# A change to a kernel

A Trainium2 kernel in raw Bass. Each change is traced through the code before it is run; then its result is given, and at the end why.

## The inputs

From the reference program:

~~~python
kernel_name = 'mk_gnn_preln_d4_gnn_r16_606a63'
~~~

The reference program's inputs, by name, type and shape:

~~~text
x: float32 [3125, 64]
src: int32 [100000]
dst: int32 [100000]
edge_type_8: int32 [100000]
edge_weight: float32 [100000]
edge_weight_n2: float32 [100000]
L0_gnn_W: float32 [64, 64]
L0_gnn_b: float32 [64]
L0_gnn_deg_coeff: float32 [2]
L0_gnn_coeff_param: float32 [3]
L0_gnn_scale_param: float32 [1]
L1_gnn_W_self: float32 [64, 64]
L1_gnn_b_self: float32 [64]
L1_gnn_W: float32 [8, 64, 64]
L1_gnn_att_src: float32 [8, 64]
L1_gnn_att_dst: float32 [8, 64]
L1_gnn_bias: float32 [8, 64]
L2_gnn_We1: float32 [128, 128]
L2_gnn_be1: float32 [128]
L2_gnn_We2: float32 [128, 1]
L2_gnn_be2: float32 [1]
L2_gnn_Wn1: float32 [192, 128]
L2_gnn_bn1: float32 [128]
L2_gnn_Wn2: float32 [128, 64]
L2_gnn_bn2: float32 [64]
L3_gnn_W_l: float32 [64, 256]
L3_gnn_b_l: float32 [256]
L3_gnn_W_r: float32 [64, 256]
L3_gnn_b_r: float32 [256]
L3_gnn_att: float32 [4, 64]
L3_gnn_bias_gat: float32 [64]
L3_gnn_gamma1: float32 [64]
L3_gnn_beta1: float32 [64]
L3_gnn_W1: float32 [64, 256]
L3_gnn_b1: float32 [256]
L3_gnn_W2: float32 [256, 64]
L3_gnn_b2: float32 [64]
L3_gnn_gamma2: float32 [64]
L3_gnn_beta2: float32 [64]
~~~

## The kernel

This version passes the check below. Parts that the changes do not touch are left out, as marked.

~~~python
from contextlib import ExitStack
import concourse.bass as bass
from concourse import mybir
ALU = mybir.AluOpType
ACT = mybir.ActivationFunctionType
AX = mybir.AxisListType
F32 = mybir.dt.float32
I32 = mybir.dt.int32
BF16 = mybir.dt.bfloat16
P = 128
N = 3125
NT = 25
NP = P * NT
NV = N // NT
E = 100000
K = 8
T = 784
EP = P * T
EL = E - (P - 1) * T
NG = T // K
# ... lines 21 to 33 left out
W = 7 * K
GW, NW = W // K, T // W
PB = 112
PIECES = T // PB
FULL = (PIECES - 1) * PB
TILES = NT + PIECES
ROWS = TILES * P
CELLS = ROWS * NP
# ... lines 42 to 54 left out
AREA = 27780
class Tally:
    def __init__(self, engine):
        self.engine, self.count = engine, {}
    def done(self, instruction, semaphore):
        self.count[semaphore.name] = self.count.get(semaphore.name, 0) + 1
        instruction.then_inc(semaphore, 1)
        self.engine.wait_ge(semaphore, self.count[semaphore.name])
class Beats:
    def __init__(self, engine, semaphore, each):
        self.engine, self.semaphore, self.each, self.g, self.k = engine, semaphore, each, 0, each
# ... lines 66 to 71 left out
    def wait(self, back=0):
        value = self.g * self.each + (self.k - back)
        if not isinstance(value, int) or value > 0:
            self.engine.wait_ge(self.semaphore, value)
    def done(self, instruction):
        self.add(instruction)
        self.wait()
def passes(engine, body):
    for h in range(2):
        body(0, h, True)
    with engine.Fori(1, LOOPS) as i:
        for h in range(2):
            body(i, h, False)
def quads(engine, body, apart=0):
    for g in range(6):
        body(g, g % 4, (g // 4, g // 2))
    with engine.Fori(0, (NG - 6 - apart) // 4) as i:
        for u in range(4):
            body(i * 4 + (6 + u), (6 + u) % 4, (i + (6 + u) // 4, i * 2 + (6 + u) // 2))
    for g in range(NG - apart, NG):
        body(g, g % 4, (g // 4, g // 2))
def windows(engine, body):
# ... lines 94 to 99 stand in the diff
    with engine.Fori(2, UNITS // 2) as i:
        for h in range(2):
            body(i * 2 + h, h)
def gnn_program(nc, x, src, dst, etype, adj_v, deg_v, w0, b0, deg_coeff, coeff_param, scale_param,
                w_self, b_self, w_rel, a_src, a_dst, bias_rel, we1, be1, we2, be2, wn1, bn1, wn2, bn2,
                w_l, b_l, w_r, b_r, att, bias_gat, gamma1, beta1, w_f1, b_f1, w_f2, b_f2, gamma2, beta2,
                out):
    with ExitStack() as ctx:
        def sb(name, shape, dt=F32):
            return ctx.enter_context(nc.sbuf_tensor(name, shape, dt))
        def sem(name):
            return ctx.enter_context(nc.semaphore(name))
# ... lines 112 to 118 stand in the diff
        rows1, rows2, rows3 = dram("rows1", [NP, 2 * R]), dram("rows2", [NP, HID]), dram("rows3", [NP, W3])
        spill1, spill3 = dram("spill1", [EP, D]), dram("spill3", [EP, HD])
        state1, state2, state3 = (
            dram(f"state{n}", [EP + 1 + P, width]) for n, width in ((1, D), (2, 2 * D), (3, D)))
        betas = dram("betas", [EP + 1, 2 * R])
        meta = sb("meta", [P, NG, M_W], I32)
        ring = sb("ring", [P, GW, M_W], I32)
        base_sb = sb("base", [P, NP // 4])
        base = base_sb[:, 0:T]
# ... lines 128 to 137 left out
        dst0, piece_dst, due = sb("dst0", [P, 1], I32), sb("piece_dst", [P, PIECES], I32), sb("due", [1, P], I32)
# ... lines 139 to 151 left out
        ident, lower, upper, ones, valid = (sb(n, [P, P]) for n in ("ident", "lower", "upper", "ones", "valid"))
# ... lines 153 to 162 left out
        sc = sb("sc", [P, 16])
# ... lines 164 to 174 left out
        arena = sb("arena", [P, AREA])
        psum = ctx.enter_context(nc.psum_tensor("psum", [P, 8, 512], F32))
        def area(at, *shape):
            n = 1
            for s in shape:
                n *= s
            assert at + n <= AREA
            v = arena[:, at:at + n]
            if len(shape) == 2:
                v = v.rearrange("p (a b) -> p a b", b=shape[1])
            if len(shape) == 3:
                v = v.rearrange("p (a b c) -> p a b c", b=shape[1], c=shape[2])
            return v
# ... lines 188 to 191 left out
        def bank(b, n=1):
            return psum[:, b:b + n, :].rearrange("p a b -> p (a b)")
# ... lines 194 to 203 left out
        def over(ap, *shape):
            return ap.to_broadcast(list(shape))
        dext = area(0, T + 2)
        ints = arena[:, 800:800 + T + 2].bitcast(I32)
        srci = arena[:, 1600:1600 + T].bitcast(I32)
        typei = arena[:, 2400:2400 + T].bitcast(I32)
        tmpa, tmpb, srcf = area(3200, T), area(4000, T + 1), area(4800, T)
        pn, im = area(22200, T), area(23000, T)
        hot_p = arena[:, 23800:23800 + 2 * K * P // 2].bitcast(BF16).rearrange("p (a c) -> p a c", c=P)
        hot_i = arena[:, 24900:24900 + 2 * K * NT // 2].bitcast(BF16).rearrange("p (a c) -> p a c", c=NT)
        words0 = arena[:, 26200:26200 + NG * 2 * K].bitcast(I32).rearrange("p (g w) -> p g w", w=2 * K)
        due_late = arena[0:1, 25200:25200 + GW * P].bitcast(I32).rearrange("o (u p) -> o u p", p=P)
        words0f = area(26200, NG, 2 * K)
        def blocks(at):
            return arena[0:PB, at:at + PIECES * P].rearrange("a (b p) -> a b p", p=P)
        dst_b, src_b = (arena[:, at:at + PIECES * P].bitcast(I32) for at in (5600, 6496))
# ... lines 220 to 228 stand in the diff
        wh = area(18496, NT, D)
        wh_unit = area(20096, TILES, D)
        squares = area(0, NP)[0:D, :]
        unit_squares = area(22200, TILES, D)
        hn_all = hn[:, :, :].rearrange("p i c -> p (i c)")
        piece_rows = hn_all[:, 0:PIECES * P].rearrange("p (w a c) -> p w a c", a=2, c=D)
        total0 = agg[:, :, :].rearrange("p i c -> p (i c)")
        g1, ds = quad(25200, D), area(12600, T, 2 * R)
# ... lines 237 to 249 left out
        picks = arena[:, 6300:6300 + 2 * 4 * P // 2].bitcast(BF16).rearrange("p (h k n) -> p h k n", k=4, n=P)
# ... lines 251 to 284 left out
        added = [sem(f"added{u}") for u in range(GW)]
# ... lines 286 to 292 left out
        padded, zeroed, consts = sem("padded"), sem("zeroed"), sem("consts")
# ... lines 294 to 299 left out
        mixed_a, taken_a = sem("mixed_a"), sem("taken_a")
        staged_m, hidden, hidden_up, lifted_m, turned_m = sem("staged_m"), sem("hidden"), sem("hidden_up"), sem("lifted_m"), sem("turned_m")
        flags_read = sem("flags_read")
        BACKWARD = (1, 3, 7, 9)
# ... lines 304 to 311 stand in the diff
            sem(n) for n in ("similar", "signs", "bent", "weighted", "work0", "summed0", "sums_taken"))
        made1, filled1, weights_set = sem("made1"), sem("filled1"), sem("weights_set")
        split1, spread1, hot1, sifting, picked1 = (sem(n) for n in ("split1", "spread1", "hot1", "sifting", "picked1"))
        apart1 = sem("apart1")
# ... lines 316 to 323 left out
        ZEROS = 7 + 2 * NW
        def need(engine, semaphore, value):
            if not isinstance(value, int) or value > 0:
                engine.wait_ge(semaphore, value)
        def groups_at(s):
            return (NG - s + 3) // 4
        def after(n, s):
            return {1: 0, "2": 1, "3a": 2, 3: 3}[n] * groups_at(s) - (0 if n == 1 else 1)
        def last1(g):
            return isinstance(g, int) and g >= NG - 4
        def past(n, s):
            return {"1a": 0, "2": 1, "3a": 2}[n] * groups_at(s)
        def late(j, n):
            return not isinstance(j, int) or j >= n
# ... lines 338 to 351 left out
        def batches_ahead(engine, prepare, body, early=False, finish=None):
# ... lines 353 to 367 left out
        def group_rows(table, g, groups=1):
# ... lines 369 to 371 left out
        def clear(engine, table, count, width, semaphore):
            engine.dma_start(table.rearrange("p (n w) -> p n w", w=width),
                             over(zero[:, 0:width].unsqueeze(1), P, count, width)).then_inc(semaphore, 16)
        def clear_columns(engine, table, at, columns, parts, semaphore):
            engine.dma_start(table[0:EP, :].rearrange(by_edge, t=T)[:, bass.ds(at, columns), :].rearrange("p t c -> p (t c)").rearrange("p (n w) -> p n w", n=parts),
                             over(zero[:, 0:columns * table.shape[1] // parts].unsqueeze(1), P, parts, columns * table.shape[1] // parts)).then_inc(semaphore, 16)
        def block_load(engine, tile, array):
            whole = FULL * P
            engine.dma_start(tile[0:PB, 0:(PIECES - 1) * P].rearrange(by_block, p=P),
                             array[0:whole].rearrange("(b a p) -> a b p", a=PB, p=P)).then_inc(blocks_in, 16)
        def last_block_load(engine, tile, array):
            whole, rest = FULL * P, E // P - FULL
            for lo, hi in ((0, 96), (96, rest)):
                engine.dma_start(tile[lo:hi, (PIECES - 1) * P:PIECES * P],
                                 array[whole + lo * P:whole + hi * P].rearrange("(a p) -> a p", p=P)).then_inc(blocks_in, 16)
            engine.dma_start(tile[rest:rest + 1, (PIECES - 1) * P:(PIECES - 1) * P + E % P], array[whole + rest * P:E].unsqueeze(0)).then_inc(blocks_in, 16)
        block = ctx.enter_context(nc.Block())
        @block.sync
        def _(sp):
# ... lines 391 to 395 left out
            with nc.allow_non_contiguous_dma(reason="the last edge of each early window"):
                sp.dma_start(ends_w[0:1, :], dst[W * P - 1:EARLY * W * P:W * P].unsqueeze(0)).then_inc(ends_in, 16)
            def edge_load(tile, array):
                for lo, hi in ((0, SPREAD), (SPREAD, P - 1)):
                    sp.dma_start(tile[lo:hi, 0:T], array[lo * T:hi * T].rearrange("(p t) -> p t", t=T)).then_inc(edges_in, 16)
                sp.dma_start(tile[P - 1:P, 0:EL], array[EP - T:E].unsqueeze(0)).then_inc(edges_in, 16)
# ... lines 402 to 429 left out
            for w in range(4):
                sp.wait_ge(added[GW - 1], w * 16 * K + 16 * K)
                clear_window(w)
            sp.wait_ge(due_set, 1)
            for at, tile in enumerate(ORDER):
# ... lines 435 to 442 left out
                elif tile < NT:
                    last = sp.value_load(due[0:1, tile * 5 + 4:tile * 5 + 5], min_val=16 * K, max_val=NW * 16 * K)
                else:
                    last = (tile - NT + 1) * (PB // W) * 16 * K
                if tile not in LATE:
                    for u in range(GW):
                        sp.wait_ge(added[u], last)
# ... lines 450 to 461 left out
            sp.dma_start(ds, put1[0:EP, :].rearrange(by_edge, t=T)).then_inc(ds_in, 16)
            def spill1a(g, s, use):
                sp.wait_ge(got[s], use * 16 * K + 16 * K)
# ... lines 465 to 515 left out
            sp.wait_ge(scored, NG)
            quads(sp, load3c)
            sp.wait_ge(result_set, 1)
            for lo, hi in ((0, SPREAD), (SPREAD, NV)):
                sp.dma_start(out.rearrange(by_node, i=NT)[lo:hi, :, :], xn[lo:hi, :, :]).then_inc(result_out, 16)
            sp.wait_ge(result_out, 32)
        @block.gpsimd
        def _(pool):
            tally = Tally(pool)
            tally.done(pool.memset(ones[:, :], 1.0), consts)
            tally.done(pool.memset(ident[:, :], 0.0), consts)
            tally.done(pool.affine_select(out=ident[:, :], in_=ident[:, :], compare_op=ALU.not_equal, fill=1.0, base=0,
                                          pattern=[[-1, P]], channel_multiplier=1), consts)
            tally.done(pool.affine_select(out=lower[:, :], in_=ones[:, :], compare_op=ALU.is_gt, fill=0.0, base=0,
                                          pattern=[[-1, P]], channel_multiplier=1), consts)
            tally.done(pool.affine_select(out=upper[:, :], in_=ones[:, :], compare_op=ALU.is_gt, fill=0.0, base=0,
                                          pattern=[[1, P]], channel_multiplier=-1), consts)
            tally.done(pool.affine_select(out=valid[:, :], in_=ones[:, :], compare_op=ALU.is_ge, fill=0.0, base=NV - 1,
                                          pattern=[[0, P]], channel_multiplier=-1), consts)
            tally.done(pool.iota(iota_row[:, :], pattern=[[1, NT * R]], base=0, channel_multiplier=0,
# ... lines 536 to 543 stand in the diff
                tally.done(pool.memset(full[D:P, :, :], 0.0), consts)
            for full in (wself_full, wn1h_full, wf1_full):
                tally.done(pool.memset(full[D:P, :], 0.0), consts)
            tally.done(pool.memset(hT_full[D:D + 1, :, :], 1.0), consts)
            def ready(*waits):
                for semaphore, value in waits:
                    need(pool, semaphore, value)
                pool.sem_inc(turns, 1)
            def put(n, table, rows, batch=None):
                for i in range(NT) if batch is None else range(batch * NB, batch * NB + NB):
# ... lines 554 to 563 left out
            def whole_segments(n, table, use, rows):
                last = bass.IndirectOffsetOnAxis(ap=open_end[:, :], axis=0)
                ready(*((states_out[s], 16 * states_before(n, s)) for s in range(4)))
                pool.indirect_dma_start(out=rows, out_offset=None, in_=table[:, :], in_offset=last).then_inc(open_moved, 16)
                ready((ended, use))
                pool.indirect_dma_start(out=table[:, :], out_offset=last, in_=rows, in_offset=None).then_inc(open_moved, 16)
                ready((open_moved, 32 * n))
# ... lines 571 to 574 left out
            def collect(n, table, index, rows, before=None):
                for i in range(NT):
                    if before is not None and i and i % NB == 0:
                        ready((agg_in, 16 * (before + i)))
                    pool.indirect_dma_start(out=rows[:, i, :], out_offset=None, in_=table[:, :],
# ... lines 580 to 589 stand in the diff
                    for k in range(K):
                        pool.indirect_dma_start(out=weights0[:, :], out_offset=bass.IndirectOffsetOnAxis(ap=words0[:, g, k:k + 1], axis=0),
                                                in_=words0f[:, g, K + k:K + k + 1], in_offset=None).then_inc(added[u], 16)
            pool.wait_ge(fill_due_set, 1)
            for w in range(NW):
                if w < EARLY:
                    last = pool.value_load(fill_due[0:1, w:w + 1], min_val=3, max_val=NT + 2)
                    pool.wait_ge(zero0_out, last)
# ... lines 598 to 600 left out
                if w == 5:
                    ready((tab_out, 16))
                    for piece in range(PIECES):
                        hold(0, tab0, wh_unit[:, NT + piece, :], piece_dst[:, piece:piece + 1])
            for b in range(NBATCH):
                ready((taken, 5 + b + 1), *(((zero_out, 16 * ZEROS),) if b == 0 else ()))
                put(1, put1, dn1, b)
            ready((rows_out, 16 * 1))
            hold(1, rows1, dinit1)
            ready((tab_out, 16 * (1 + 1 * NBATCH)))
            def gather1(g, s, uses):
                ready((ring_in[s], uses[0] * 16 + 16), *(((kept[s], uses[0] * 16),) if late(g, 4) else ()))
                gather("1a", tab1, g1, M_REL, s)
            quads(pool, gather1)
            ready((beta_out, 16), (weights_set, 1))
# ... lines 616 to 631 left out
            for b in range(NBATCH):
                ready((taken_a, 10 + 3 * b + 3), (rows_up, NBATCH + 2 * b + 2), *(((zero3_out, 16 * NG),) if b == 0 else ()))
                put(3, put3, xr_rows, b)
            ready((rows_out, 16 * (1 + 2 * NBATCH)), (tab_out, 16 * (1 + 3 * NBATCH)), (put_out, 16 * 3 * NT))
            hold(3, rows3, hold3)
            def gather3(g, s, uses):
                ready((ring_in[s], (uses[0] + past("3a", s)) * 16 + 16),
# ... lines 639 to 642 left out
            def messages3(g, s, uses):
                ready((loaded[s], uses[0] * 16 + 16 * (1 + after(3, s))), *(((heads3, g - 1),) if late(g, 2) else ()))
                for k in range(KD, K):
                    message = pool.tensor_tensor(y3[:, s % 2, k, :].rearrange("p (h c) -> p h c", c=D),
                                                 gc3[:, s, k, 0:HD].rearrange("p (h c) -> p h c", c=D),
                                                 over(score[:, :, bass.ds(g * K, K)][:, :, k:k + 1], P, H, D), ALU.mult)
# ... lines 649 to 654 left out
        def _(act):
            block_load(act, deg_b, deg_v)
            block_load(act, adj_b, adj_v)
            act.wait_ge(padded, 4)
            last_block_load(act, deg_b, deg_v)
# ... lines 660 to 670 stand in the diff
            for table in (state1, state2, state3):
                act.dma_start(table[EP:EP + P, :], zero[:, 0:table.shape[1]]).then_inc(zero_out, 16)
                act.dma_start(table[EP + P:, :], zero[0:1, 0:table.shape[1]]).then_inc(zero_out, 16)
            act.wait_ge(consts, 1)
            act.dma_start(betas[EP:EP + 1, :], ones[0:1, 0:2 * R]).then_inc(zero_out, 16)
# ... lines 676 to 685 left out
            for tile, array in row_loads:
                act.dma_start(tile, array.partition_broadcast(P)).then_inc(params_in, 16)
            with nc.allow_non_contiguous_dma(reason="bias columns"):
# ... lines 689 to 692 left out
            def deviation(n):
                act.wait_ge(root_in, n + 1)
                act.activation(lnv[:, 2, :], lnv[:, 1, :], ACT.Sqrt, bias=sc[:, 13:14], scale=1.0 / D).then_inc(root_out, 1)
            def deviation_of(use, b):
                act.wait_ge(root_in, use + 1)
                at = bass.ds(b * NB, NB)
                act.activation(lnv[:, 2, at], lnv[:, 1, at], ACT.Sqrt, bias=sc[:, 13:14], scale=1.0 / D).then_inc(root_out, 1)
            def lift(s, b, read=None):
# ... lines 701 to 705 left out
                act.activation(hT[:, :, :], bank(6, 2)[0:D, 0:BC].rearrange("d (j n) -> d j n", n=P), ACT.Copy).then_inc(lifted, 1)
# ... lines 707 to 717 left out
            def sign(at, c):
# ... lines 719 to 722 left out
                act.activation(signed[:, c % 2, :].rearrange("p (b n) -> p b n", b=2), psum[:, 4 + c % 2 * 2:6 + c % 2 * 2, 0:NP // 8],
                               ACT.Copy, scale=sc[:, 12:13]).then_inc(signs, 1)
# ... lines 725 to 743 left out
            act.activation(ds[:, :, 0:R], f1.rearrange("p r t -> p t r"), ACT.Copy).then_inc(soft_exp, 1)
            act.wait_ge(soft_exp, 3)
            act.dma_start(betas[0:EP, :].rearrange(by_edge, t=T), ds).then_inc(beta_out, 16)
# ... lines 747 to 752 left out
            def messages1(g, s, use, again):
# ... lines 754 to 756 left out
                else:
                    act.wait_ge(loaded[s], use * 16 + 16)
                if again:
                    act.wait_ge(filled1, (g - 3) * K + 1)
                    act.wait_ge(states_out[s], use * 16)
# ... lines 762 to 782 left out
            def keep_states(use, work, run, table, rows, g, s, uses):
                act.wait_ge(work, g * 2 + 4)
                need(act, states_out[s], (uses[0] + states_before(2 * use, s)) * 16)
                act.activation(rows[:, s:s + 2, :, :], run[:, s:s + 2, :, :].rearrange("p a d k -> p a k d"), ACT.Copy).then_inc(state_rows, 1)
                act.wait_ge(state_rows, uses[1] + 1)
                act.dma_start(group_rows(table, g, 2), rows[:, s:s + 2, :, :].rearrange("p a k d -> p (a k) d")).then_inc(states_out[s], 16)
            def pass_sums(use, work, run, reset, table, rows):
                def marks_and_states(g, s, uses):
# ... lines 791 to 795 left out
                    act.activation(reset[:, s:s + 2, :, 1:K], over(marks.unsqueeze(2), P, 2, D, K - 1), ACT.Copy).then_inc(resets, 1)
                    if late(g, 2):
                        keep_states(use, work, run, table, rows, g - 2, (s - 2) % 4, before_of(g, s, uses, 2))
                act.wait_ge(weights_set, use + 1)
# ... lines 800 to 802 left out
            def ends2(b):
# ... lines 804 to 807 left out
                act.activation(tb2[:, 2:4, 0:HID], halves[:, :, 0:HID], ACT.Copy).then_inc(rows_up, 1)
# ... lines 809 to 830 left out
            def lift_turned(at, rows):
                act.wait_ge(turned, at + 1)
                act.activation(rows[0:D, :, :], bank(6, 2)[0:D, 0:BC].rearrange("d (j n) -> d j n", n=P), ACT.Copy).then_inc(lifted, 1)
            def lift2(b):
# ... lines 835 to 837 left out
                act.activation(mT2, bank(4, 2)[:, 0:BC], ACT.Copy).then_inc(lifted_m, 1)
# ... lines 839 to 842 left out
            def rows3_of(b):
                for n, j in enumerate(ACT3):
# ... lines 845 to 847 left out
                    act.activation(xr_rows[:, i, 0:HD], sides[:, HD:2 * HD], ACT.Copy).then_inc(rows_up, 1)
# ... lines 849 to 879 left out
            batches(act, lift3)
            act.wait_ge(root_in, 18)
            act.activation(bnv[:, 3, :], bnv[:, 2, :], ACT.Sqrt).then_inc(root_out, 1)
        @block.tensor
# ... lines 884 to 921 stand in the diff
                need(pe, lifted, 5 * s + b)
                pe.sem_inc(turns, 1)
                for j in range(NB):
                    mm = pe.transpose(bank(6, 2)[0:D, j * P:(j + 1) * P], hst[:, j, :], ident[:, :])
                mm.then_inc(turned, 1)
            def products(s, body, finish=None):
                batches_ahead(pe, lambda b: turn(s, b), body, finish=finish)
            def mix(s, b, main, narrow=None, cut=True):
# ... lines 930 to 933 left out
                for lo, hi, done, used, base in parts(s) if cut else ((0, NB, mixed, taken, 5 * s),):
                    need(pe, used, base + b)
# ... lines 936 to 938 left out
                    for j in range(lo, hi):
                        mm = product(j, 0, main)
                    mm.then_inc(done, 1)
            def spread(column, b, at):
                return pe.matmul(bank(b)[:, at:at + P], lhsT=over(column, P, P), rhs=ident[:, :], start=True, stop=True)
            def carry(use, tail, width):
                pe.wait_ge(c_tail, use + 1)
                pe.transpose(bank(0)[0:width, 0:P], tail, ident[:, :]).then_inc(c_turn, 1)
                pe.wait_ge(c_scan, use + 1)
                pe.transpose(bank(1)[:, 0:width], cT[0:width, 1:P + 1] if use in BACKWARD else cT[0:width, 0:P],
                             ident[0:width, 0:width]).then_inc(c_back, 1)
# ... lines 950 to 980 left out
            pe.matmul(bank(1)[:, 0:1], lhsT=upper[:, :], rhs=nodev[:, 1, NT - 1:NT], start=True, stop=True).then_inc(spread_up, 1)
# ... lines 982 to 984 left out
            pe.transpose(bank(3)[0:1, 0:P], nodev[:, 2, NT - 1:NT], ident[:, :]).then_inc(turned0, 1)
# ... lines 986 to 999 left out
            def dots0(at, c):
# ... lines 1001 to 1003 left out
                for half in range(2):
                    side, lo = slice(half * D, half * D + D), (2 * c + half) * NP // 8
# ... lines 1006 to 1016 left out
            for half in range(2):
                side = slice(half * D, half * D + D)
                by_place = total0[side, :].rearrange("d (p i) -> d i p", i=NT)
                for i in range(NT):
                    mm = pe.matmul(bank(i // NB)[side, i % NB * D:(i % NB + 1) * D], lhsT=by_place[:, i, :], rhs=ident[side, side], start=True, stop=True)
                    if half and i % NB == NB - 1:
                        mm.then_inc(turned0, 1)
                if half == 0:
                    mm.then_inc(turned0, 1)
                    pe.wait_ge(turned0, 4)
# ... lines 1027 to 1033 stand in the diff
                mix(1, b, wrel_all, wa_full[:, :, :].rearrange("d a r -> d (a r)"))
            products(1, mix1)
            pe.wait_ge(taken, 2 * NBATCH)
            pe.wait_ge(split1, 1)
            def spread1_of(u, h):
                if late(u, 2):
                    pe.wait_ge(hot1, u - 1)
                for k in range(4):
                    mm = pe.matmul(bank(h)[:, k * P:(k + 1) * P], lhsT=over(src_place[:, bass.ds(u * 4 + k, 1)], P, P), rhs=ident_b,
                                   start=True, stop=True)
                mm.then_inc(spread1, 1)
            def sift1(u, h):
                pe.wait_ge(hot1, u + 1)
                if late(u, 2):
# ... lines 1048 to 1053 left out
            def source_scores(u, h):
                spread1_of(u, h)
                if late(u, 1):
# ... lines 1057 to 1072 left out
            def add_up(n, rows_of, banks, per_bank, width, g, s, uses, filled, steps, used, each, reads, summed):
# ... lines 1074 to 1077 left out
                for j in range(banks):
                    columns = slice(j * per_bank, (j + 1) * per_bank)
# ... lines 1080 to 1185 left out
        def _(dve):
            tally = Tally(dve)
            def step(instruction):
                tally.done(instruction, vec)
# ... lines 1190 to 1192 left out
            for tile, value in ((dst_b[:, (PIECES - 1) * P:], N - 1), (src_b[:, (PIECES - 1) * P:], N)):
                dve.memset(tile, value).then_inc(padded, 1)
            for tile in (adj_b, deg_b):
                dve.memset(tile[:, (PIECES - 1) * P:], 0.0).then_inc(padded, 1)
# ... lines 1197 to 1200 left out
            tally.done(dve.memset(piece_dst[:, :], 0), vec)
            dve.wait_ge(zeroed, 2)
            dve.wait_ge(padded, 9)
            def softplus(x, ax, result, uses):
                step(dve.scalar_tensor_tensor(out=ax, in0=x, scalar=-1.0, in1=x, op0=ALU.mult, op1=ALU.max))
# ... lines 1206 to 1212 stand in the diff
            step(dve.scalar_tensor_tensor(out=logt, in0=degt, scalar=-1.0, in1=degt, op0=ALU.mult, op1=ALU.max))
            dve.sem_inc(plus_in, 1)
            def keys_of(first, last):
                at, n = slice(first, last), last - first
                far, key_at, dst_at, rows_at = tmpt[:, at, :], keyt[:, at, :], dstf[:, at, :], rowt[:, at, :]
# ... lines 1218 to 1224 left out
                step(dve.tensor_tensor(far, dst_at, spread(dstf[:, at, 0:1], PB, n, P), ALU.is_equal))
                step(dve.tensor_tensor(dst_at, rows_at, spread(piece_row[0:PB, at].unsqueeze(2), PB, n, P), ALU.subtract))
                step(dve.tensor_tensor(dst_at, dst_at, far, ALU.mult))
                step(dve.tensor_tensor(rows_at, rows_at, dst_at, ALU.subtract))
                tally.done(dve.scalar_tensor_tensor(out=key_at, in0=rows_at, scalar=float(NP), in1=key_at, op0=ALU.mult, op1=ALU.add), blocks_set)
            def bases_of(first, last):
# ... lines 1231 to 1248 stand in the diff
            step(dve.tensor_scalar(reach[:, :], reach[:, :], 1.0 / NV, -(NV - 1) / 2 / NV, ALU.mult, ALU.add))
            step(dve.tensor_scalar(reach[:, :], reach[:, :], ROUND, -ROUND, ALU.add, ALU.add))
# ... lines 1251 to 1306 stand in the diff
            step(dve.tensor_tensor(ns[:, :], mid, dext[:, 0:T], ALU.is_equal))
            step(dve.tensor_tensor(nl[:, :], mid, dext[:, 2:T + 2], ALU.is_equal))
            step(dve.tensor_scalar(neg[:, :], ns[:, :], -1.0, BIG, ALU.add, ALU.mult))
            step(dve.tensor_scalar(neg_last[:, :], nl[:, :], -1.0, BIG, ALU.add, ALU.mult))
            tally.done(dve.tensor_reduce(flags[:, 0:1], ns[:, :], AX.X, ALU.min), to_spread)
            tally.done(dve.tensor_reduce(flags[:, 1:2], nl[:, :], AX.X, ALU.min), to_spread)
            step(dve.memset(tmpb[:, 0:1], 1.0))
            step(dve.tensor_tensor_scan(tmpb[:, 1:T + 1], nl[:, :], zero[:, 0:T], 1.0, ALU.mult, ALU.add))
            step(dve.tensor_tensor(first_last[:, :], tmpb[:, 0:T], tmpb[:, 1:T + 1], ALU.subtract))
            step(dve.tensor_reduce(opened[:, 0:1], tmpb[:, 0:T], AX.X, ALU.add))
# ... lines 1317 to 1321 left out
            step(dve.tensor_copy(meta[:, :, M_SRC:M_SRC + K], by_group(srci)))
            step(dve.scalar_tensor_tensor(out=tmpa, in0=srcf, scalar=float(R), in1=etypef[:, :], op0=ALU.mult, op1=ALU.add))
            step(dve.tensor_copy(meta[:, :, M_REL:M_REL + K], by_group(tmpa)))
            softplus(par[:, 5:6], sc[:, 1:2], sc[:, 2:3], 2)
            step(dve.tensor_reduce(sc[:, 3:4], par[:, 2:5], AX.X, ALU.max))
            step(dve.tensor_scalar(sc[:, 4:7], par[:, 2:5], sc[:, 3:4], None, ALU.subtract))
            dve.sem_inc(plus_in, 1)
            dve.wait_ge(plus_out, 5)
            step(dve.tensor_reduce(sc[:, 7:8], sc[:, 4:7], AX.X, ALU.add))
            step(dve.reciprocal(sc[:, 8:9], sc[:, 7:8]))
            step(dve.tensor_scalar(sc[:, 4:7], sc[:, 4:7], sc[:, 8:9], None, ALU.mult))
            step(dve.tensor_tensor(sc[:, 10:11], sc[:, 4:5], sc[:, 5:6], ALU.is_ge))
# ... lines 1334 to 1352 left out
            def norm_batch(use, b, squares_of=None):
# ... lines 1354 to 1362 left out
                dve.wait_ge(root_out, use + 1)
# ... lines 1364 to 1399 left out
            def one_hot(i, h, first):
# ... lines 1401 to 1403 left out
                for hots, place, width in ((hot_p, pn, P), (hot_i, im, NT)):
                    dve.tensor_tensor(hots[:, h * K:h * K + K, :], spread(ladder[:, 0:width].unsqueeze(1), P, K, width),
                                      spread(place[:, bass.ds(g * K, K)].unsqueeze(2), P, K, width), ALU.is_equal).then_inc(hot, 1)
# ... lines 1407 to 1409 left out
            dve.wait_ge(tallied, 1 + NG)
# ... lines 1411 to 1443 left out
            for u in range(GW):
                step(dve.tensor_scalar(rounds, group, 1.0 / GW, (GW - u) / GW - (GW - 1) / 2 / GW, ALU.mult, ALU.add))
                step(dve.tensor_scalar(rounds, rounds, ROUND, -ROUND, ALU.add, ALU.add))
                step(dve.tensor_scalar(due_late[:, u, :], rounds, 1.0, 16.0 * K, ALU.max, ALU.mult))
            step(dve.tensor_scalar(ends, ends, 1.0 / (P * W), -0.5 - 0.5 / (P * W), ALU.mult, ALU.add))
            step(dve.tensor_scalar(ends, ends, ROUND, -ROUND, ALU.add, ALU.add))
            tally.done(dve.tensor_scalar(due[:, :], ends, 16.0 * K, 16.0 * K, ALU.mult, ALU.add), due_set)
            dve.wait_ge(hold_in, 16 * PIECES)
            for half in range(2):
                tally.done(dve.tensor_copy(piece_rows[:, :, half, :], wh_unit[:, NT:TILES, :]), piece_up)
            step(dve.tensor_tensor(unit_squares, wh_unit, wh_unit, ALU.mult))
            tally.done(dve.tensor_reduce(rnv[:, 0, :], unit_squares, AX.X, ALU.add), norm_in)
# ... lines 1456 to 1459 left out
            step(dve.tensor_scalar(per_dst[:, :], per_dst[:, :], sc[:, 10:11], None, ALU.mult))
            step(dve.tensor_tensor(wh_unit, wh_unit, spread(per_dst[:, :].unsqueeze(2), P, TILES, D), ALU.mult))
            dve.wait_ge(turned0, 3)
            tally.done(dve.tensor_copy(piece_T, bank(6, 2)[:, 0:PIECES * P].rearrange("p (w n) -> p w n", n=P)), piece_set)
            for side, name in ((0, "a_src"), (1, "a_dst")):
                prod = area(22200, R, D)[0:D, :, :]
                step(dve.tensor_tensor(prod, wrel_sb[:, :, :], row[name][0:D, :].rearrange("p (r f) -> p r f", f=D), ALU.mult))
                tally.done(dve.tensor_reduce(wa[:, side, :], prod, AX.X, ALU.add), wa_set)
            sides_b = rowb[:, row_at["b_l"]:row_at["b_l"] + 2 * HD].rearrange("p (a f) -> p a f", a=2)
            for rows, folded in ((wlr_sb[:, :, :], wla), (sides_b, att_b)):
                n = rows.shape[0]
                prod = area(22800, 2, HD)[0:n, :, :]
# ... lines 1472 to 1478 stand in the diff
                                  (wlr_full[D:D + 1, :, :], sides_b[D:D + 1, :, :]), (wla_full[D:D + 1, :, :], att_b[D:D + 1, :, :])):
                tally.done(dve.tensor_copy(weights, bias), wa_set)
            def dots_of(c):
                return psum[:, 4 + c % 2 * 2:6 + c % 2 * 2, 0:NP // 8]
            def halves_of(rows):
                return rows.rearrange("p (b n) -> p b n", b=2)
            def bend0(at, c):
                dve.wait_ge(signs, at * 4 + c + 1)
                dve.scalar_tensor_tensor(out=dots_of(c), in0=dots_of(c), scalar=sc[:, 11:12],
# ... lines 1488 to 1506 left out
            def join0(b):
# ... lines 1508 to 1510 left out
                dve.scalar_tensor_tensor(out=mixed0[:, at, :], in0=wh[:, at, :], scalar=sc[:, 6:7], in1=sums, op0=ALU.mult, op1=ALU.add).then_inc(weighted, 1)
# ... lines 1512 to 1517 left out
            def nodes1(b):
# ... lines 1519 to 1521 left out
                for lo, hi, done, used, base in parts(1):
                    dve.wait_ge(done, base + b + 1)
# ... lines 1524 to 1530 left out
                    dve.tensor_copy(tb1[:, lo:hi, :, :].rearrange("p j r c -> p (j r) c"), product(lo * R * D, (hi - lo) * R * D, D)).then_inc(used, 1)
# ... lines 1532 to 1552 left out
            def select1(u, h):
# ... lines 1554 to 1556 left out
                for k in range(4):
                    column = bass.ds(u * 4 + k, 1)
# ... lines 1559 to 1569 left out
            dve.wait_ge(hold_in, 16 * (PIECES + 1))
# ... lines 1571 to 1587 left out
            def over_partitions(use, source, width, op):
# ... lines 1589 to 1595 left out
                dve.wait_ge(c_turn, use + 1)
# ... lines 1597 to 1602 left out
                dve.wait_ge(c_back, use + 1)
                step(dve.tensor_copy(cin[:, 0:width], bank(1)[:, 0:width]))
                dve.sem_inc(c_in, 1)
            def segment_totals(use, values, totals, n, op, marks, last_marks, spare, at_end, ends=lambda: first_last[:, :], ready=None):
# ... lines 1607 to 1619 left out
                for r in range(n):
                    step(dve.scalar_tensor_tensor(out=spare, in0=totals[:, r, :], scalar=1.0, in1=ending, op0=ALU.mult, op1=ALU.mult,
                                                  accum_out=heads[:, r:r + 1]))
# ... lines 1623 to 1679 left out
            dve.wait_ge(filled1, NG * K)
# ... lines 1681 to 1685 left out
            def nodes1b(b):
# ... lines 1687 to 1691 left out
                for lo, hi, done, used, base in parts(2):
                    n = hi - lo
                    dve.wait_ge(done, base + b + 1)
# ... lines 1695 to 1703 left out
                    dve.tensor_tensor(own, own, red1[:, lo:hi, :], ALU.add).then_inc(used, 1)
# ... lines 1705 to 1738 left out
            dve.wait_ge(hold_in, 16 * (PIECES + 2))
# ... lines 1740 to 1785 left out
            dve.wait_ge(scan2, NG * 2 * K)
# ... lines 1787 to 1844 left out
            dve.wait_ge(hold_in, 16 * (PIECES + 3))
            fills3, beats3 = Beats(dve, filled3, K), Beats(dve, work3, STEPS3)
            halves3 = [slice(0, K // 2), slice(K // 2, K)]
            def relu3(g, h, part):
# ... lines 1849 to 1852 left out
                columns = halves3[part]
                beats3.add(dve.scalar_tensor_tensor(out=pr3[:, columns, :], in0=bank(4 * h + 2 * part, 2).rearrange("p (k c) -> p k c", c=HD),
                                                    scalar=0.0, in1=spread(att_relu.unsqueeze(1), P, K // 2, HD), op0=ALU.max, op1=ALU.mult))
            def reduce3(part):
                columns = slice(part * K // 4, (part + 1) * K // 4)
# ... lines 1858 to 1886 left out
            dve.wait_ge(scored, NG)
# ... lines 1888 to 1893 left out
            segment_totals(8, score, f3, H, "sum", ns[:, :], lambda: nl[:, :], spare3, lambda: first_last[:, :], ready=lambda r: dve.wait_ge(soft_exp, 3 + r + 1))
# ... lines 1895 to 1922 left out
            dve.wait_ge(work3c, NG * 2)
# ... lines 1924 to 1931 left out
            def batch_norm(n, gamma, beta):
                col = [bnv[:, k, :] for k in range(6)]
                def over_nodes(rows, use):
                    step(dve.tensor_reduce(col[0], rows.rearrange("p i c -> p c i"), AX.X, ALU.add))
                    dve.sem_inc(to_spread, 1)
                    dve.wait_ge(spread_up, 3 + use + 1)
# ... lines 1938 to 1981 left out
~~~

## The check

Each version is built for the chip and then run in the instruction-level simulator with its race detector on. The run must end, and the outputs must be finite and agree with the reference within bounds. A version can fail by a data race, a semaphore race, a deadlock, NaN or inf, wrong values, a read of memory that it has not written, or a refusal by the build. The simulator fills memory that was never written with NaN and refuses most reads of bytes that still belong to an earlier tile.

## Change 1, to the kernel above

~~~diff
--- before.py
+++ after.py
@@ -94,6 +94,16 @@
     body(0)
     with engine.Fori(1, NW) as w:
         body(w)
+def early_groups(engine, body):
+    for g in range(W // K):
+        body(g, g % 4)
+def other_groups(engine, body):
+    body(GW, GW % 4)
+    with engine.Fori(2, NG // 4) as i:
+        for u in range(4):
+            body(i * 4 + u, u)
+    for g in range(NG // 4 * 4, NG):
+        body(g, g % 4)
 def units(engine, body):
     for u in range(4):
         body(u, u % 2)
@@ -112,7 +122,7 @@
         def dram(name, shape):
             return nc.dram_tensor(name, shape, F32).ap()
         tab0, tab1 = dram("tab0", [NP, D]), dram("tab1", [NP * R, D])
-        weights0 = dram("weights0", [CELLS + EP, 1])
+        weights0, pairs0 = dram("weights0", [CELLS, 1]), dram("pairs0", [T, 2 * P])
         tab2, tab3 = dram("tab2", [NP, W2]), dram("tab3", [NP, W3])
         put1 = dram("put1", [EP + NP, 2 * R])
         put2, put3 = dram("put2", [EP + NP, HID]), dram("put3", [EP + NP, W3])
@@ -220,9 +230,9 @@
         adj_b, deg_b = area(7392, PIECES * P), area(8288, PIECES * P)
         by_block = "a (b p) -> a b p"
         adjt, degt, dstf, rowt, tmpt, logt, keyt, baset = (blocks(at) for at in (7392, 8288, 9184, 10080, 10976, 11872, 12768, 13664))
-        key, trash, later, gain = area(14600, T), area(15400, T), area(16200, T), area(17000, T)
-        parts0 = arena[:, 17800:17800 + 3 * T // 2].bitcast(BF16).rearrange("p (t a) -> p t a", a=3)
-        alike = arena[:, 19000:19000 + 8 * P // 2].bitcast(BF16).rearrange("p (a c) -> p a c", c=P)
+        key, same = area(14600, T), area(15400, 2, K, P)
+        rows_bc = area(17800, 4, K, 2 * P)
+        bases_up = [bank(2 * h, 2).rearrange("p (k c) -> p k c", c=P) for h in range(2)]
         cells, per_src, whT = area(0, 3, NP), area(9600, NP), area(12800, NP)
         piece_T = area(16000, PIECES, P)
         signed = area(16896, 2, NP // 4)
@@ -304,8 +314,8 @@
         node_vec = {n: sem(f"node_vec{n}") for n in (1, 2, 3, 4, 6)}
         norm_in, norm_out = sem("norm_in"), sem("norm_out")
         wa_set = sem("wa_set")
-        blocks_set, columns_up, spread0, alike_set, gained, taken0, apart = (
-            sem(n) for n in ("blocks_set", "columns_up", "spread0", "alike_set", "gained", "taken0", "apart"))
+        blocks_set, columns_up, pairs_out, bases_set, merged = (sem(n) for n in ("blocks_set", "columns_up", "pairs_out", "bases_set", "merged"))
+        rows_in = [sem(f"rows_in{s}") for s in range(4)]
         squared, norms_up, piece_up, piece_set, turned0, due_set = (
             sem(n) for n in ("squared", "norms_up", "piece_up", "piece_set", "turned0", "due_set"))
         similar, signs, bent, weighted, work0, summed0, sums_taken = (
@@ -536,8 +546,6 @@
                                  allow_small_or_imprecise_dtypes=True), consts)
             tally.done(pool.iota(piece_row[:, :], pattern=[[P, PIECES]], base=NP, channel_multiplier=1,
                                  allow_small_or_imprecise_dtypes=True), consts)
-            tally.done(pool.iota(trash, pattern=[[1, T]], base=CELLS, channel_multiplier=T,
-                                 allow_small_or_imprecise_dtypes=True), consts)
             tally.done(pool.iota(node_trash[:, :], pattern=[[1, NT]], base=EP, channel_multiplier=NT,
                                  allow_small_or_imprecise_dtypes=True), consts)
             for full in (hT_full, wrel_full, we1_full, wlr_full, wa_full, wla_full):
@@ -580,10 +588,10 @@
                                             in_offset=bass.IndirectOffsetOnAxis(ap=index[:, i:i + 1], axis=0)).then_inc(agg_in, 16)
             def add0(w):
                 if w:
-                    ready((apart, w * 2 + 2 * GW + 2))
+                    ready((merged, (w + 1) * GW))
                 for u in range(GW):
                     if w == 0:
-                        ready((apart, u * 2 + 3))
+                        ready((merged, u + 1))
                     if w:
                         ready((added[u], w * 16 * K))
                     g = w * GW + u
@@ -660,11 +668,41 @@
             last_block_load(act, adj_b, adj_v)
             for at, array in ((0, deg_coeff), (2, coeff_param), (5, scale_param), (6, be2)):
                 act.dma_start(par[:, at:at + array.shape[0]], array.partition_broadcast(P)).then_inc(blocks_in, 16)
-            for n, ax in ((0, logt), (1, sc[:, 1:2])):
+            def softened(n, ax):
                 act.wait_ge(plus_in, n + 1)
                 act.activation(ax, ax, ACT.Exp, scale=-1.0).then_inc(plus_out, 1)
                 act.wait_ge(plus_out, 2 * n + 1)
                 act.activation(ax, ax, ACT.Ln, bias=1.0).then_inc(plus_out, 1)
+            softened(0, logt)
+            def write_pairs(first, last, use):
+                rows = pairs0.rearrange("(b a) (x p) -> a b x p", a=PB, x=2)
+                for n, tile in ((0, keyt), (1, baset)):
+                    act.wait_ge(blocks_set, 2 * use + n + 1)
+                    act.dma_start(rows[:, first:last, n, :], tile[:, first:last, :]).then_inc(pairs_out, 16)
+                act.wait_ge(pairs_out, 32 * use + 32)
+            def load_rows(g, s):
+                if late(g, 4):
+                    act.wait_ge(merged, g - 3)
+                act.dma_start(rows_bc[:, s, :, :], pairs0[bass.ds(g * K, K), :].partition_broadcast(P)).then_inc(rows_in[s], 16)
+            def lift_bases(g, s, use):
+                act.wait_ge(rows_in[s], use * 16 + 16)
+                if late(g, 2):
+                    act.wait_ge(merged, g - 1)
+                act.activation(bases_up[s % 2], rows_bc[:, s, :, P:2 * P], ACT.Copy).then_inc(bases_set, 1)
+            write_pairs(0, 1, 0)
+            for g in range(GW + 1):
+                load_rows(g, g % 4)
+                lift_bases(g, g % 4, g // 4)
+            write_pairs(1, PIECES, 1)
+            for g in range(GW + 1, GW + 3):
+                load_rows(g, g % 4)
+            with act.Fori(2, NG // 4) as i:
+                for u in range(4):
+                    load_rows(i * 4 + (u + 2), (u + 2) % 4)
+                    lift_bases(i * 4 + u, u, i)
+            for g in range(NG // 4 * 4, NG):
+                lift_bases(g, g % 4, g // 4)
+            softened(1, sc[:, 1:2])
             act.wait_ge(plus_in, 3)
             act.activation(sc[:, 4:7], sc[:, 4:7], ACT.Exp).then_inc(plus_out, 1)
             act.wait_ge(zeroed, 2)
@@ -884,38 +922,12 @@
         def _(pe):
             pe.wait_ge(consts, 8)
             def turn_blocks(first, last, use):
-                for n, rows in ((0, keyt), (1, baset)):
-                    pe.wait_ge(blocks_set, use * 2 + n + 1)
-                    for b in range(first, last):
-                        mm = pe.transpose(bank(4 + 2 * n + b // 4)[:, b % 4 * PB:(b % 4 + 1) * PB], rows[:, b, :], ident[0:PB, 0:PB])
-                    mm.then_inc(columns_up, 1)
+                pe.wait_ge(blocks_set, use * 2 + 1)
+                for b in range(first, last):
+                    mm = pe.transpose(bank(4 + b // 4)[:, b % 4 * PB:(b % 4 + 1) * PB], keyt[:, b, :], ident[0:PB, 0:PB])
+                mm.then_inc(columns_up, 1)
             turn_blocks(0, 1, 0)
-            pe.wait_ge(apart, 1)
-            def spread_keys(u, h):
-                if late(u, 2):
-                    pe.wait_ge(alike_set, u - 1)
-                for k in range(4):
-                    mm = pe.transpose(bank(h)[:, k * P:(k + 1) * P], over(key[:, bass.ds(u * 4 + k, 1)], P, P), ident[:, :])
-                mm.then_inc(spread0, 1)
-            def pass_on(u, h):
-                pe.wait_ge(alike_set, u + 1)
-                if late(u, 2):
-                    pe.wait_ge(taken0, u - 1)
-                for k in range(4):
-                    mm = pe.matmul(bank(2 + h)[:, k * 3:k * 3 + 3], lhsT=alike[:, h * 4 + k, :],
-                                   rhs=parts0[:, bass.ds(u * 4 + k, 1), :].rearrange("p t a -> p (t a)"), start=True, stop=True)
-                mm.then_inc(gained, 1)
-            def merge_window(w):
-                for v in range(W // 4):
-                    spread_keys(w * (W // 4) + v, v % 2)
-                    if v:
-                        pass_on(w * (W // 4) + (v - 1), (v - 1) % 2)
-                pass_on(w * (W // 4) + (W // 4 - 1), (W // 4 - 1) % 2)
-            merge_window(0)
             turn_blocks(1, PIECES, 1)
-            pe.wait_ge(apart, 2 * GW + 2)
-            for w in range(1, NW):
-                merge_window(w)
             pe.wait_ge(params_in, PARAMS)
             def turn(s, b):
                 pe.wait_ge(staged, 5 * s + b + 1)
@@ -1027,7 +1039,7 @@
             pe.wait_ge(sums_taken, 1)
             pe.wait_ge(wa_set, 8)
             wrel_all = wrel_full[:, :, :].rearrange("d r f -> d (r f)")
-            pe.wait_ge(consts, 20)
+            pe.wait_ge(consts, 19)
             def mix1(b):
                 if isinstance(b, int) and b == 0:
                     pe.wait_ge(weighted, TILES * 4 + NBATCH)
@@ -1206,7 +1218,7 @@
                 dve.sem_inc(plus_in, 1)
                 dve.wait_ge(plus_out, 2 * uses)
                 step(dve.scalar_tensor_tensor(out=result, in0=x, scalar=0.0, in1=ax, op0=ALU.max, op1=ALU.add))
-            dve.wait_ge(consts, 10)
+            dve.wait_ge(consts, 9)
             dve.wait_ge(blocks_in, 16 * 20)
             src_blocks, dst_blocks = (tile[0:PB, :].rearrange(by_block, p=P) for tile in (src_b, dst_b))
             step(dve.tensor_scalar(degt, degt, par[0:PB, 0:1], par[0:PB, 1:2], ALU.mult, ALU.add))
@@ -1231,18 +1243,23 @@
                 at = slice(first, last)
                 step(dve.scalar_tensor_tensor(out=baset[:, at, :], in0=degt[:, at, :], scalar=0.0, in1=logt[:, at, :], op0=ALU.max, op1=ALU.add))
                 tally.done(dve.tensor_tensor(baset[:, at, :], baset[:, at, :], adjt[:, at, :], ALU.mult), blocks_set)
-            def columns(tile, n, use, *ranges):
-                dve.wait_ge(columns_up, use * 2 + n + 1)
+            def columns(use, *ranges):
+                dve.wait_ge(columns_up, use + 1)
                 for lo, hi in ranges:
-                    step(dve.tensor_scalar(tile[:, lo:hi], bank(4 + 2 * n + lo // (4 * PB))[:, lo % (4 * PB):lo % (4 * PB) + hi - lo], 1.0, None, ALU.mult))
-            def parts_of(lo, hi):
-                rest0, base_at = gain[:, lo:hi], base[:, lo:hi]
-                step(dve.tensor_copy(parts0[:, lo:hi, 0], base_at))
-                step(dve.tensor_tensor(rest0, base_at, parts0[:, lo:hi, 0], ALU.subtract))
-                step(dve.tensor_copy(parts0[:, lo:hi, 1], rest0))
-                step(dve.tensor_tensor(rest0, rest0, parts0[:, lo:hi, 1], ALU.subtract))
-                step(dve.tensor_copy(parts0[:, lo:hi, 2], rest0))
-                tally.done(dve.tensor_tensor(trash[:, lo:hi], key[:, lo:hi], trash[:, lo:hi], ALU.subtract), apart)
+                    step(dve.tensor_scalar(key[:, lo:hi], bank(4 + lo // (4 * PB))[:, lo % (4 * PB):lo % (4 * PB) + hi - lo], 1.0, None, ALU.mult))
+                lo, hi = ranges[0][0], ranges[-1][1]
+                step(dve.tensor_copy(words0[:, lo // K:hi // K, 0:K], by_group(key[:, lo:hi])))
+            def by_group(ap):
+                return ap.rearrange("p (g k) -> p g k", k=K)
+            def merge(g, s):
+                dve.wait_ge(bases_set, g + 1)
+                if late(g, 2):
+                    dve.wait_ge(merged, g - 1)
+                for k in range(K):
+                    total = dve.scalar_tensor_tensor(out=same[:, s % 2, k, :], in0=rows_bc[:, s, k, 0:P], scalar=key[:, bass.ds(g * K, K)][:, k:k + 1],
+                                                     in1=bases_up[s % 2][:, k, :], op0=ALU.is_equal, op1=ALU.mult,
+                                                     accum_out=words0f[:, bass.ds(g, 1), K + k:K + k + 1].rearrange("p g k -> p (g k)"))
+                total.then_inc(merged, 1)
             keys_of(0, 1)
             dve.wait_ge(ends_in, 16)
             step(dve.tensor_copy(reach[:, :], ends_w[:, :]))
@@ -1251,56 +1268,14 @@
             tally.done(dve.tensor_scalar(fill_due[:, :], reach[:, :], 1.0, 3.0, ALU.mult, ALU.add), fill_due_set)
             dve.wait_ge(plus_out, 2)
             bases_of(0, 1)
-            columns(key, 0, 0, (0, PB))
-            columns(base, 1, 0, (0, PB))
-            parts_of(0, PB)
-            def by_group(ap):
-                return ap.rearrange("p (g k) -> p g k", k=K)
-            def mark_alike(u, h):
-                dve.wait_ge(spread0, u + 1)
-                if late(u, 2):
-                    dve.wait_ge(gained, u - 1)
-                for k in range(4):
-                    column = bass.ds(u * 4 + k, 1)
-                    marked = dve.scalar_tensor_tensor(out=alike[:, h * 4 + k, :], in0=bank(h)[:, k * P:(k + 1) * P], scalar=key[:, column],
-                                                      in1=upper[:, :], op0=ALU.is_equal, op1=ALU.mult, accum_out=later[:, column])
-                marked.then_inc(alike_set, 1)
-            def take_gains(u, h):
-                dve.wait_ge(gained, u + 1)
-                dve.tensor_reduce(gain[:, bass.ds(u * 4, 4)], bank(2 + h)[:, 0:12].rearrange("p (k a) -> p k a", a=3), AX.X, ALU.add).then_inc(taken0, 1)
-            def merge(first, batch, groups, units_done):
-                dve.wait_ge(alike_set, units_done)
-                dve.scalar_tensor_tensor(out=later[:, batch], in0=later[:, batch], scalar=1.0, in1=trash[:, batch], op0=ALU.min, op1=ALU.mult).then_inc(apart, 1)
-                dve.wait_ge(taken0, units_done)
-                dve.wait_ge(apart, first + 1)
-                dve.tensor_tensor(words0f[:, groups, K:2 * K], by_group(base[:, batch]), by_group(gain[:, batch]), ALU.add)
-                dve.tensor_tensor(words0[:, groups, 0:K], by_group(key[:, batch]), by_group(later[:, batch]), ALU.subtract).then_inc(apart, 1)
-            def merge_group(u):
-                merge(1 + 2 * u, slice(u * K, u * K + K), slice(u, u + 1), 2 * u + 2)
-            def merge_window(w):
-                per = W // 4
-                for v in range(per):
-                    mark_alike(w * per + v, v % 2)
-                    if v:
-                        take_gains(w * per + (v - 1), (v - 1) % 2)
-                take_gains(w * per + (per - 1), (per - 1) % 2)
-                merge(w * 2 + 2 * GW, bass.ds(w * W, W), bass.ds(w * GW, GW), w * per + per)
-            for v in range(W // 4):
-                mark_alike(v, v % 2)
-                if v:
-                    take_gains(v - 1, (v - 1) % 2)
-                if v and v % 2 == 0:
-                    merge_group(v // 2 - 1)
-            take_gains(W // 4 - 1, (W // 4 - 1) % 2)
-            merge_group(GW - 1)
+            columns(0, (0, PB))
+            early_groups(dve, merge)
             keys_of(1, PIECES)
             bases_of(1, PIECES)
-            columns(key, 0, 1, (PB, 4 * PB), (4 * PB, T))
-            columns(base, 1, 1, (PB, 4 * PB), (4 * PB, T))
-            parts_of(PB, T)
+            columns(1, (PB, 4 * PB), (4 * PB, T))
             step(dve.tensor_copy(piece_dst[0:PB, :], dst_blocks[:, :, 0]))
-            with dve.Fori(1, NW) as w:
-                merge_window(w)
+            other_groups(dve, merge)
+            dve.wait_ge(merged, NG)
             dve.wait_ge(edges_in, 16 * 11)
             step(dve.tensor_copy(dext, ints))
             mid = dext[:, 1:T + 1]
@@ -1472,7 +1447,7 @@
                 step(dve.scalar_tensor_tensor(out=prod, in0=rows, scalar=SLOPE, in1=spread(row["att"][0:n, :].unsqueeze(1), n, 2, HD),
                                               op0=ALU.mult, op1=ALU.mult))
                 tally.done(dve.tensor_reduce(folded[:, :, :], prod.rearrange("p a (h c) -> p a h c", c=D), AX.X, ALU.add), wa_set)
-            dve.wait_ge(consts, 20)
+            dve.wait_ge(consts, 19)
             for r in range(R):
                 step(dve.tensor_tensor(row["b_self"], row["b_self"], row["bias_rel"][:, r * D:(r + 1) * D], ALU.add))
             for weights, bias in ((wself_full[D:D + 1, :], row["b_self"][D:D + 1, :]), (we1_full[D:D + 1, 1, :], row["be1"][D:D + 1, :]),
~~~

### Trace

**1. Hunks in order.**
- Adds `early_groups` (g 0..6) and `other_groups` (7, a loop, the tail).
- `weights0` shrinks to `[CELLS, 1]`; `pairs0 [T, 2P]` is new DRAM.
- Arena: `trash`, `later`, `gain`, `parts0` and `alike` go. `same` takes 15400, `rows_bc` takes 17800, and `bases_up` is PSUM banks 0-1 and 2-3.
- Semaphores: five go; `pairs_out`, `bases_set`, `merged` and `rows_in[0..3]` come.
- Pool: one iota goes; `add0` waits on `merged`.
- ACT: `softened`, `write_pairs`, `load_rows`, `lift_bases`.
- PE: only key transposes remain; the consts wait drops to 19.
- DVE: consts waits 9 and 19, new `columns` and `merge`, old merging removed, then `wait_ge(merged, NG)`.

**2. Group coverage.** DVE runs 0..6, then 7, then i=2..23 giving 8..95, then 96 and 97: 98 increments. ACT lifts 0..7, then 8..95, then 96 and 97. Loads are 0..7, 8, 9, then i=2,u=0 loads 10 and i=23,u=3 loads 23*4+5=97. Each group is loaded once, and its slot is g%4: `(u + 2) % 4` for i*4+u+2.

**3. Can the three queues lock?** ACT passes `softened(0)` on plus_in 1, then `write_pairs(0,1,0)` waits for blocks_set 1 and 2, given by `keys_of(0,1)` and `bases_of(0,1)`. DVE reaches the second after plus_out 2. DVE `columns(0)` needs columns_up 1, and PE gives it after blocks_set 1. Lift 2 needs merged 1, load 4 needs merged 1, lift 7 needs merged 6. Early merges reach 7 with only lifts 0..6. Then `write_pairs(1,PIECES,1)` needs blocks_set 3 and 4, which DVE gives with no help from ACT. Load 10 waits merged 7, already there. Load 11 waits merged 8, which is merge 7, whose lift came earlier. Mid-loop, load g+2 needs merged g-1, that is merge g-2, whose lift precedes it on ACT. The last, lift 97, needs merged 96. No cycle. `softened(1)` waits plus_in 2, which DVE gives after the merges; the old loop had ACT blocked at the same value.

**4. Are slot reuses ordered?** Load g overwrites slot g%4 after `act.wait_ge(merged, g - 3)`, so merge g-4 is complete. That merge waited bases_set g-3, so lift g-4 has read the slot too. Each `rows_in[s]` has one DMA in flight, and `use * 16 + 16` is its full count: g=8 gives 48 on the third load, g=96 gives 400 with use 24. The DMA page's warning on shared in-flight semaphores is met. `pairs_out` has two DMAs together, but ACT waits only for both: 32, then 64.

**5. PSUM.** Lift g writes banks 0-1 or 2-3 after merged g-1, so merge g-2 has left that pair; merge g-1 reads the other pair. This satisfies the Trainium skill page "PSUM — Partial Sum Buffer", which forbids two engines in the same bank and quadrant at once. PE writes bank 4 for b=0, then banks 4 and 5. Does the second transpose meet DVE's read of bank 4? It waits blocks_set 3, incremented after `columns(0, ...)` finished through `step`. The offsets 112..448 in bank 4 and 0..336 in bank 5 match. columns_up is 1 then 2, one increment per call. Next PE users of banks 0-3 that are printed hang on DVE work after `wait_ge(merged, NG)`; those in the left-out lines cannot be read.

**6. DVE operands.** `in0` is fp32 SBUF, `in1` PSUM, output SBUF: one tensor from PSUM, which is legal. `same[:, s % 2]` is rewritten after merged g-1, so merge g-2 has completed. The `key` columns were written by `step`. The inc is on k=7 only; VectorE is strict FIFO, and earlier `marked.then_inc` had that form. `accum_out` is `[P,1]` from `rearrange("p g k -> p (g k)")` with both counts 1 although the g stride is 16. Only size-one dimensions are joined, so the address is unambiguous; whether the builder accepts it is not printed.

**7. Layout of values.** `pairs0` row b*112+a holds keys in x=0 and bases in x=1, the same order as transposed column t=b*112+a. Block 0 covers columns 0..111, and groups 0..7 need 0..63. The sum over 128 entries where the key matches gives the base total, itself included. Previously the last duplicate got base plus gain; the value is the same total.

**8. Duplicates now scatter to one cell. Does a value get lost?** The scatter is a plain write, with no accumulate in the printed call. The Trainium skill page "DMA: Bandwidth & Descriptors" says a repeated row keeps one writer's data. Each duplicate sums the same row in the same order, so all writers carry equal bits. The finite result is right whichever wins. Whether the race detector objects to repeats inside one DMA, the Trainium skill does not say.

**9. Could two columns, and so two unordered DMAs, hit one cell?** An edge with its column's first dst goes to `piece_row`, NP+128b+a, unique per column. Any other dst begins in that column, and its continuation in the next column is that column's first. Padding: column 781 has 32 real edges and 96 pads with src 3125; columns 782 and 783 are all pads with their own piece rows. No cross-column repeat, given sorted dst. Largest key is below 4096*3200=13,107,200, below 2^24 and inside `[CELLS, 1]`.

**10. Arena.** `same` ends at 17448 and `rows_bc` at 17800+8192=25992, before words0 at 26200. `key` ends at 15384; baset ends at 14560. Overlaps with `wh`, `wh_unit`, `pn`, `im`, `hot_p` and `due_late` matter only if those are written early. ACT is held by plus_in 2 and DVE by merged 98. Pool's `hold(0, tab0, wh_unit...)` at w==5 waits tab_out, whose producer is left out; it rests on `wh`, itself under `rows_bc`. No printed early writer lands there.

**11. Pool and counts.** Window 0 waits merged u+1 for g=u; window 1 waits 14 for g up to 13; window 13 waits 98. Key words come from `columns` before any merge of that range; `columns(1)` writes groups 14..97, while pool is reading groups below 14. Consts: ones 1, ident 2-3, lower, upper, valid 6, iota_row 7, piece_row 8, node_trash 9, then six and three memsets and one more: 19. All three printed high waits match, and PE's 8 is still met.

**12. Weighing.** No printed line shows a fault. The riskiest new access is the `rows_bc` reload under DVE and ACT readers, closed by `act.wait_ge(merged, g - 3)`. Remaining doubt: repeated indices in one scatter, the size-one rearrange, and unseen users of the enlarged arena range. The forecast is a pass.

Verdict before the run: it passes the check (chance of passing: 80 in 100).

### Result

The version passed the check.

## Why change 1 passed

A near version failed with a data race:

~~~text
RaceCondition: Single-core race (core 0)
WRITE(arena) without proper synchronization with prior op WRITE(arena) which is DVE instruction #35, but this WRITE is only synchronized with DVE instructions through #34.
[cut]
~~~

From that version to this one:

~~~diff
--- before.py
+++ after.py
@@ -231,5 +231,5 @@
         by_block = "a (b p) -> a b p"
         adjt, degt, dstf, rowt, tmpt, logt, keyt, baset = (blocks(at) for at in (7392, 8288, 9184, 10080, 10976, 11872, 12768, 13664))
-        key, same = area(14600, T), area(15400, K, P)
+        key, same = area(14600, T), area(15400, 2, K, P)
         rows_bc = area(17800, 4, K, 2 * P)
         bases_up = [bank(2 * h, 2).rearrange("p (k c) -> p k c", c=P) for h in range(2)]
@@ -1254,6 +1254,8 @@
             def merge(g, s):
                 dve.wait_ge(bases_set, g + 1)
+                if late(g, 2):
+                    dve.wait_ge(merged, g - 1)
                 for k in range(K):
-                    total = dve.scalar_tensor_tensor(out=same[:, k, :], in0=rows_bc[:, s, k, 0:P], scalar=key[:, bass.ds(g * K, K)][:, k:k + 1],
+                    total = dve.scalar_tensor_tensor(out=same[:, s % 2, k, :], in0=rows_bc[:, s, k, 0:P], scalar=key[:, bass.ds(g * K, K)][:, k:k + 1],
                                                      in1=bases_up[s % 2][:, k, :], op0=ALU.is_equal, op1=ALU.mult,
                                                      accum_out=words0f[:, bass.ds(g, 1), K + k:K + k + 1].rearrange("p g k -> p (g k)"))
~~~

The easiest place to break was the scratch output `same`, which is written and never read. `merge` issues eight writes per group and increments `merged` only after the last.

The near version had one buffer, `area(15400, K, P)`, written as `out=same[:, k, :]`, and waited only on `bases_set`. `lift_bases` for group g waits for `merged` g-1, so that wait proves merge g-2 complete at most. Merge g-1's writes to the same bytes stayed unordered.

The message reports this shape: two DVE writes to `arena`, the prior one #35, with synchronization only through #34. The pair is likely the k=0 writes of merges 0 and 1. That VectorE's issue order does not count as order here comes from the message.

The passing version has `area(15400, 2, K, P)` and `out=same[:, s % 2, k, :]`, so merge g meets merge g-2's bytes. `dve.wait_ge(merged, g - 1)` states that order directly. The `bases_set` chain seems to imply it already for g≥2; the halves without the added wait were not run.

The row slots are held by `act.wait_ge(merged, g - 3)` and the full count on `rows_in[s]`; the bank pairs by `act.wait_ge(merged, g - 1)` before each lift from g=2 on.

The trace in hindsight. The forecast was right. Step 6 decided it: it found that `same[:, s % 2]` is rewritten only after merge g-2 has completed. Steps 4 and 5 closed the row slots and the bank pairs. Step 12 ranked the `rows_bc` reload as riskiest, while the near version broke at `same`.

Recounted: 7+1+88+2=98 merges, `rows_in` 48 at g=8 and 400 at g=96, consts 9+6+3+1=19, `same` ending at 17448 and `rows_bc` at 25992.

The pass settles, for the checker, the size-one `rearrange` in `accum_out`, the repeated scatter indices within one DMA, and the left-out users of the arena range. Steps 5 and 10 rested in part on left-out lines. The chip is not settled by it.

To carry over. When per-group merging writes a throwaway full-size output beside `accum_out`, check that scratch buffer for write-after-write on its own engine: count how many groups back the semaphore wait proves complete, and match that to the number of buffers.
